# A change to a kernel

A Trainium2 kernel in raw Bass. Each change is traced through the code before it is run; then its result is given, and at the end why.

## The inputs

From the reference program:

~~~python
kernel_name = 'mk_perceiver_d2_seqx_r2_81bd69'
~~~

The reference program's inputs, by name, type and shape:

~~~text
x: float32 [4, 128, 512]
ctx_1024: float32 [4, 2048, 512]
mask_BxS2_bk0: bool [4, 2048]
L0_xattn_Wq: float32 [512, 512]
L0_xattn_bq: float32 [512]
L0_xattn_Wk: float32 [512, 512]
L0_xattn_bk: float32 [512]
L0_xattn_Wv: float32 [512, 512]
L0_xattn_bv: float32 [512]
L0_xattn_Wo: float32 [512, 512]
L0_xattn_bo: float32 [512]
L0_attn_mask: bool [1024, 1024]
L0_attn_Wq: float32 [512, 512]
L0_attn_bq: float32 [512]
L0_attn_Wk: float32 [512, 512]
L0_attn_bk: float32 [512]
L0_attn_Wv: float32 [512, 512]
L0_attn_bv: float32 [512]
L0_attn_Wo: float32 [512, 512]
L0_attn_bo: float32 [512]
L0_ffn_clip_x: float32 [1]
L0_ffn_clip_down: float32 [1]
L0_ffn_w_gate: float32 [1408, 512]
L0_ffn_w_up: float32 [1408, 512]
L0_ffn_w_down: float32 [512, 1408]
L1_xattn_ln_x_g: float32 [512]
L1_xattn_ln_x_b: float32 [512]
L1_xattn_ln_l_g: float32 [512]
L1_xattn_ln_l_b: float32 [512]
L1_xattn_Wq: float32 [512, 1024]
L1_xattn_Wkv: float32 [512, 2048]
L1_xattn_Wout: float32 [1024, 512]
L1_xattn_ln_o_g: float32 [512]
L1_xattn_ln_o_b: float32 [512]
L1_attn_W_qkv: float32 [1536, 512]
L1_attn_b_qkv: float32 [1536]
L1_ffn_w1: float32 [512, 2048]
L1_ffn_b1: float32 [2048]
L1_ffn_w2: float32 [2048, 512]
L1_ffn_b2: float32 [512]
~~~

## The kernel

This version passes the check below. Parts that the changes do not touch are left out, as marked.

~~~python
from contextlib import ExitStack
import concourse.bass as bass
from concourse import mybir
P = 128
B = 4
D = 512
KT = D // P
SKV = 2048
CH = 512
NCH = B * SKV // CH
H = 16
F0 = 1408
# ... lines 13 to 15 left out
BANK = 512
# ... lines 17 to 42 left out
    def sb(self, name, shape, dt=F32):
        return self.ctx.enter_context(self.nc.sbuf_tensor(f"{self.prefix}_{name}", shape, dt))
# ... lines 45 to 189 left out
def context_attention_0(nc, g, d):
    DH, HG, W = D // H, 4, 33
    UNITS = 8
# ... lines 193 to 195 left out
    with ExitStack() as ctx:
# ... lines 197 to 206 left out
        with ExitStack() as sub:
# ... lines 208 to 214 left out
            r = s.sb("r", [P, 4, 2 * BANK])
            p_hi, p_lo = s.sb("p_hi", [P, 4, 2 * BANK], F16), s.sb("p_lo", [P, 4, 2 * BANK], F16)
# ... lines 217 to 235 left out
            scores, neg_done, ln_done, exp_done = s.sem("scores"), s.sem("neg_done"), s.sem("ln_done"), s.sem("exp_done")
# ... lines 237 to 257 left out
            with nc.Block() as block:
# ... lines 259 to 323 left out
                def _(act):
# ... lines 325 to 338 left out
                    def below_zero(c, u):
# ... lines 340 to 347 left out
                        nc.scalar.activation(r[:, u % 4, :], r[:, u % 4, :], ACT.Exp, scale=-1.0)\
                            .then_inc(exp_done, 1)
# ... lines 350 to 374 left out
                def _(dve):
# ... lines 376 to 394 left out
                    def larger(c, u):
                        dve.wait_ge(exp_done, UNITS * c + u + 1)
# ... lines 397 to 449 left out
                def _(pe):
                    def project(c, n):
# ... lines 452 to 457 left out
                        elif n < 6:
# ... lines 459 to 462 left out
                        step = 0
                        for i, j in ((0, 0), (0, 1), (1, 0)):
                            for k in range(KT):
                                x = (c_hi, c_lo)[j][e]
                                if n < 4:
                                    mm = nc.tensor.matmul(out, wk[i][:, k, n * P:(n + 1) * P], x[:, k, :],
                                                          start=(step == 0), stop=(step == 11))
                                else:
                                    t = n - 4
                                    mm = nc.tensor.matmul(out, x[:, k, t * P:(t + 1) * P], wv[i][:, k, :],
                                                          start=(step == 0), stop=(step == 11))
                                step += 1
# ... lines 475 to 491 left out
                    def output(c, u):
# ... lines 493 to 498 left out
                        for h in range(8):
                            out = g.PS[:, O0 + half, h * W:(h + 1) * W]
                            for step, (p, v) in enumerate(((p_hi, v_hi), (p_lo, v_hi), (p_hi, v_lo))):
                                mm = nc.tensor.matmul(out, p[:, u % 4, h * P:(h + 1) * P],
                                                      v[e][:, t, 8 * half + h, :],
                                                      start=(u < 2 and h == 0 and step == 0),
                                                      stop=(u >= 6 and h == 7 and step == 2),
                                                      skip_group_check=True)
# ... lines 507 to 561 left out
def linear_attention_0(nc, g, d, qw):
    DH, HG, W = D // H, 4, 33
    with ExitStack() as ctx:
        m = Memory(nc, ctx, "l0")
        q, k, v = m.sb("q", [P, B, KT, HG * P]), m.sb("k", [P, KT, D]), m.sb("v", [P, B, H, W])
        with ExitStack() as sub:
# ... lines 568 to 574 left out
            product, neg_done, exp_done, pos_done, phi_done = s.sem("product"), s.sem("neg_done"), s.sem("exp_done"), s.sem("pos_done"), s.sem("phi_done")
# ... lines 576 to 582 left out
            with nc.Block() as block:
# ... lines 584 to 611 left out
                def _(act):
                    for n in range(2 * KT):
                        act.wait_ge(neg_done, n + 1)
                        nc.scalar.activation(ex[:, n, :], ex[:, n, :], ACT.Exp).then_inc(exp_done, 1)
                @block.vector
                def _(dve):
# ... lines 618 to 624 left out
                    def phi(n):
                        dve.wait_ge(pos_done, n + 1)
                        dve.wait_ge(exp_done, n + 1)
# ... lines 628 to 816 left out
def quantised_ffn_0(nc, g, d, qw):
    with ExitStack() as ctx:
# ... lines 819 to 849 left out
        ones, diag, sdb = m.sb("ones", [P, P]), m.sb("diag", [P, KT, P]), m.sb("sdb", [P, D])
        clip_exp, step, top_done, all_done = m.sem("clip_exp"), m.sem("step"), m.sem("top_done"), m.sem("all_done")
        zq_done, turned, copied_a, copied_v = m.sem("zq_done"), m.sem("turned"), m.sem("copied_a"), m.sem("copied_v")
        gates, ups, sil_done, h_done, hmax_done = m.sem("gates"), m.sem("ups"), m.sem("sil_done"), m.sem("h_done"), m.sem("hmax_done")
        ones_set, diag_done, spread, spread_out = m.sem("ones_set"), m.sem("diag_done"), m.sem("spread"), m.sem("spread_out")
        scale_done, hr_done, hc_done, hq_done = m.sem("scale_done"), m.sem("hr_done"), m.sem("hc_done"), m.sem("hq_done")
        downs, y_done, x_done = m.sem("downs"), m.sem("y_done"), m.sem("x_done")
        with nc.Block() as block:
            @block.gpsimd
            def _(pool):
                nc.gpsimd.memset(ones[:], 1.0).then_inc(ones_set, 1)
                hi, lo = g.next_weights[0]
                pool.wait_ge(diag_done, KT)
# ... lines 863 to 872 left out
            def _(act):
# ... lines 874 to 881 left out
                for i in range(FT0):
# ... lines 883 to 892 left out
                    elif i < 8:
# ... lines 894 to 903 left out
            def _(dve):
                count = [0]
                def one(ins):
                    ins.then_inc(step, 1)
                    count[0] += 1
                    dve.wait_ge(step, count[0])
                def act_scale(i):
# ... lines 911 to 914 left out
                    one(nc.vector.scalar_tensor_tensor(out=s_act[:, c], in0=g.PS[:, i, BANK - 1:BANK], scalar=1.0 / 127.0,
# ... lines 916 to 932 left out
                for k in range(KT):
                    nc.vector.tensor_scalar(diag[:, k, :], g.ident[:], sc["w_down"][:, k:k + 1], None, ALU.mult)\
                        .then_inc(diag_done, 1)
# ... lines 936 to 964 left out
            def _(pe):
                def over_partitions(i):
# ... lines 967 to 970 left out
                    nc.tensor.matmul(g.PS[:, i, BANK - 1:BANK], ones[0:1, :], peak[:, i:i + 1], start=True, stop=True)\
# ... lines 972 to 999 left out
                        pe.wait_ge(h_done, i - 3)
                    for k in range(KT):
                        mm = nc.tensor.matmul(g.PS[:, 4 + i % 4, :], q["w_up"][:, k, i * P:(i + 1) * P], zqT[:, k, :],
                                              start=(k == 0), stop=(k == KT - 1))
                    mm.then_inc(ups, 1)
                pe.wait_ge(ones_set, 1)
                pe.wait_ge(diag_done, KT)
                pe.wait_ge(sil_done, FT0)
                for k in range(KT):
                    mm = nc.tensor.matmul(g.PS[:, 3, k * P:(k + 1) * P], ones[:], diag[:, k, :], start=True, stop=True)
                mm.then_inc(spread, 1)
                for i in range(5):
                    if i >= 2:
                        pe.wait_ge(qw.copied, 2 * FT0 + i - 1)
                    qw.turn(g, pe, "w_down", i, (0, 2)[i % 2])
                over_partitions(1)
                for i in range(5, FT0):
                    if i >= 2:
                        pe.wait_ge(qw.copied, 2 * FT0 + i - 1)
                    qw.turn(g, pe, "w_down", i, (0, 2)[i % 2])
                pe.wait_ge(h_done, FT0)
                for b in range(B):
                    for i in range(FT0):
                        pe.wait_ge(hq_done, i + 1)
                        if b == 0:
                            pe.wait_ge(qw.copied, 2 * FT0 + i + 1)
                        mm = nc.tensor.matmul(g.PS[:, 4 + b, :], hq[:, i, b * P:(b + 1) * P], q["w_down"][:, i, :],
                                              start=(i == 0), stop=(i == FT0 - 1))
                    mm.then_inc(downs, 1)
def context_attention_1(nc, g, d):
    HF, DH, W = 2, 64, 65
    FT = H // HF
    NT = CH // P
    UNITS = 16
    GQ = 4
    RING, S0, O0 = 4, 4, 6
    NJ = NCH + 1
    TURN = UNITS - KT - 1
    SPREAD = (13, 5)
    RING_ORDER = []
    for j in range(NJ):
        for v in range(UNITS):
            if v % 2 == 0 and (j >= 1 or v >= 2):
                RING_ORDER.append(("plain", j if v else j - 1, v - 2 if v else H - 2))
                RING_ORDER.append(("plain", j if v else j - 1, v - 1 if v else H - 1))
            if j >= 1 and v == SPREAD[0]:
                RING_ORDER += [("tops", j, 0), ("tops", j, 1)]
            if j >= 2 and v == SPREAD[1]:
                RING_ORDER += [("tops", j - 1, 2), ("tops", j - 1, 3)]
            RING_ORDER.append(("values", j, v // 2) if v % 2 else ("keys", j, v // 2))
            if TURN <= v < TURN + KT and j < NCH:
                RING_ORDER.append(("turn", j, v - TURN))
    RING_ORDER += [("plain", NCH, H - 2), ("plain", NCH, H - 1), ("tops", NCH, 2), ("tops", NCH, 3)]
    PLACE = {use: n for n, use in enumerate(RING_ORDER)}
    def ring_bank(kind, j, n):
        return PLACE[(kind, j, n)] % RING
    def side_of(v):
        return v % 2
    def tile_of(v):
        return (v % 8) // 2
    def group_of(v):
        return v // 8
    def batch_at(j, t):
        return batch_of(j - 1) if j >= 1 else t
    def diags_by(j, gp):
        return 2 * B + 2 * (j - 1) + gp + 1 if j >= 1 else B * (gp + 1)
    def sums_by(j, gp, side):
        return B * GQ + 4 * (j - 1) + 2 * gp + side + 1
    with ExitStack() as ctx:
        acc = Memory(nc, ctx, "a1").sb("acc", [P, B, H, W])
        weights_in = Memory(nc, ctx, "a1").sem("weights_in")
        wo, wqk = [g.next[:, 2 * i:2 * i + 2, :].rearrange("p i n -> p (i n)").bitcast(F32) for i in range(2)]
        wo, wqk = wo.rearrange("p (k n) -> p k n", k=FT), wqk.rearrange("p (k n) -> p k n", k=KT)
        loop = ctx.enter_context(ExitStack())
        m_ = Memory(nc, loop, "a1")
        q_hi, q_lo = m_.sb("q_hi", [P, B, FT, P], F16), m_.sb("q_lo", [P, B, FT, P], F16)
        top = m_.sb("top", [P, B, H])
        x_hi = [m_.sb(f"x_hi{i}", [P, KT, CH], F16) for i in range(2)]
        x_lo = [m_.sb(f"x_lo{i}", [P, KT, CH], F16) for i in range(2)]
        gx, bx, maskc = m_.sb("gx", [P, KT]), m_.sb("bx", [P, KT]), m_.sb("maskc", [P, NCH * NT])
        negones, ident2 = m_.sb("negones", [P, P], BF16), m_.sb("ident2", [P, DH], BF16)
        wk, wv = [[w[:].rearrange("p (k n) -> p k n", k=KT) for w in halves] for halves in g.next_weights]
        with ExitStack() as sub:
            s = Memory(nc, sub, "a1q")
            lT, wq, wq_in = s.sb("lT", [P, KT, D]), s.sb("wq", [P, KT, H * DH]), s.sem("wq_in")
            z, gl, bl = s.sb("z", [P, B, D]), s.sb("gl", [P, KT]), s.sb("bl", [P, KT])
            cols, mask8 = s.sb("cols", [P, 2, KT]), s.sb("mask8", [P, NCH * NT], U8)
            affine_in, cols_in, made = s.sem("affine_in"), s.sem("cols_in"), s.sem("made")
            layer_norm(nc, g, "a1in", g.x, z, lT, affine=(gl, bl), ready=(affine_in, 32), twice=True,
                       loads=[(gl[:], d["L1x_gl"], affine_in), (bl[:], d["L1x_bl"], affine_in),
                              (wq[:].rearrange("p k n -> p (k n)"), d["L1x_wq"], wq_in),
                              (cols[:, 0, :], d["L1x_gx"], cols_in), (cols[:, 1, :], d["L1x_bx"], cols_in),
                              (mask8[:], d["maskcol"], cols_in)])
            qf = s.sb("qf", [P, FT, D])
            product, q_done = s.sem("product"), s.sem("q_done")
            hi_done, lo_done, x_hi_done, x_lo_done = (s.sem("hi_done"), s.sem("lo_done"), s.sem("x_hi_done"),
                                                      s.sem("x_lo_done"))
            with nc.Block() as block:
# ... lines 1098 to 1101 left out
                def _(pe):
                    pe.wait_ge(wq_in, 16)
                    for f in range(FT):
# ... lines 1105 to 1108 left out
                    pe.wait_ge(hi_done, FT)
                    idle_matmuls(nc, g, 40)
                @block.scalar
                def _(act):
                    for f in range(FT):
# ... lines 1114 to 1119 left out
                @block.vector
                def _(dve):
                    nc.vector.memset(negones[:], -1.0).then_inc(made, 1)
                    nc.vector.tensor_tensor(ident2[:], g.identb[:, 0:DH], g.identb[:, DH:P], ALU.add).then_inc(made, 1)
                    dve.wait_ge(cols_in, 48)
                    nc.vector.tensor_scalar(gx[:], cols[:, 0, :], X_SCALE, None, ALU.mult).then_inc(made, 1)
                    nc.vector.tensor_scalar(bx[:], cols[:, 1, :], X_SCALE, None, ALU.mult).then_inc(made, 1)
                    nc.vector.tensor_scalar(maskc[:], mask8[:], -MASKED, MASKED, ALU.mult, ALU.add).then_inc(made, 1)
                    dve.wait_ge(x_hi_done, 1)
                    nc.vector.scalar_tensor_tensor(out=x_lo[0][:].rearrange("p k n -> p (k n)"),
                                                   in0=lT[:].rearrange("p k n -> p (k n)"), scalar=X_SCALE,
                                                   in1=x_hi[0][:].rearrange("p k n -> p (k n)"), op0=ALU.mult,
                                                   op1=ALU.subtract).then_inc(x_lo_done, 1)
                    for f in range(FT):
                        dve.wait_ge(hi_done, f + 1)
                        nc.vector.tensor_tensor(q_lo[:, :, f, :], qf[:, f, :].rearrange("p (b n) -> p b n", b=B),
                                                q_hi[:, :, f, :], ALU.subtract).then_inc(lo_done, 1)
        def mm_keys(out, e, f):
            step = 0
            for i, j in ((0, 0), (0, 1), (1, 0)):
                for k in range(KT):
                    mm = nc.tensor.matmul(out, wk[i][:, k, f * P:(f + 1) * P], (x_hi, x_lo)[j][e][:, k, :],
                                          start=(step == 0), stop=(step == 11))
                    step += 1
            return mm
        def mm_values(out, e, t, group):
            step = 0
            for i, j in ((0, 0), (0, 1), (1, 0)):
                for k in range(KT):
                    mm = nc.tensor.matmul(out, (x_hi, x_lo)[j][e][:, k, t * P:(t + 1) * P],
                                          wv[i][:, k, group * BANK:(group + 1) * BANK],
                                          start=(step == 0), stop=(step == 11))
                    step += 1
            return mm
        with ExitStack() as sub:
            s = Memory(nc, sub, "a1c")
            cf = s.sb("cf", [P, NT, D])
            mask8 = [s.sb(f"mask8{i}", [P, CH], U8) for i in range(2)]
            maskr = [s.sb(f"maskr{i}", [P, CH], BF16) for i in range(2)]
            junk = s.sb("junk", [P, CH], BF16)
            xf = s.sb("xf", [P, 2, CH])
            k_hi = [s.sb(f"k_hi{i}", [P, FT, CH], F16) for i in range(2)]
            k_lo = [s.sb(f"k_lo{i}", [P, FT, CH], F16) for i in range(2)]
            v_hi = [s.sb(f"v_hi{i}", [P, NT, H, W], F16) for i in range(2)]
            v_lo = [s.sb(f"v_lo{i}", [P, NT, H, W], F16) for i in range(2)]
            pf, neg = s.sb("pf", [P, 2, BANK]), s.sb("neg", [P, 2, 2, BANK], BF16)
            p_hi, p_lo = s.sb("p_hi", [P, 4, BANK], F16), s.sb("p_lo", [P, 4, BANK], F16)
            diag = [s.sb(f"diag{i}", [P, FT, 2, DH], BF16) for i in range(2)]
            topb, topx = s.sb("topb", [P, 2, FT], BF16), s.sb("topx", [P, 2, FT], BF16)
            diag0 = [s.sb(f"diag0{b}", [P, FT, 2, DH], BF16) for b in range(B)]
            topb0, topx0 = s.sb("topb0", [P, 2, B, FT], BF16), s.sb("topx0", [P, 2, B, FT], BF16)
            ctop0 = s.sb("ctop0", [P, B, H])
            ctop, drop, alpha = s.sb("ctop", [P, H]), s.sb("drop", [P, 2, H]), s.sb("alpha", [P, 2, H])
            stats, mv, veps = s.sb("stats", [P, NT, 6]), s.sb("mv", [P, NT, 2]), s.sb("veps", [P, NT])
            lnv, y0, t1, t2, t3 = (s.sb(n, [P, NT]) for n in ("lnv", "y0", "t1", "t2", "t3"))
            rstd, nmr = s.sb("rstd", [P, NT]), s.sb("nmr", [P, NT])
            def half(h):
                return slice((h % 2) * DH, (h % 2 + 1) * DH)
            def build_diag(diagonal, tops, fs):
                n = fs.stop - fs.start
                return nc.vector.tensor_tensor(
                    diagonal[:, fs, :, :], ident2[:].unsqueeze(1).unsqueeze(1).to_broadcast([P, n, 2, DH]),
                    tops[:, :, fs].rearrange("p a f -> p f a").unsqueeze(3).to_broadcast([P, n, 2, DH]), ALU.mult)
            loaded, mask_in = s.sem("loaded"), [s.sem("mask_in0"), s.sem("mask_in1")]
            stats_done, aggr_done, var_done, ln_done, y0_done = (s.sem(n) for n in (
                "stats_done", "aggr_done", "var_done", "ln_done", "y0_done"))
            newton, z_done, turned, x_done, x_hi_done, x_lo_done = (s.sem(n) for n in (
                "newton", "z_done", "turned", "x_done", "x_hi_done", "x_lo_done"))
            k_product, k_hi_done, k_lo_done = s.sem("k_product"), s.sem("k_hi_done"), s.sem("k_lo_done")
            v_product, v_hi_done, v_lo_done = s.sem("v_product"), s.sem("v_hi_done"), s.sem("v_lo_done")
            plain, maskr_done, ctop_done = s.sem("plain"), s.sem("maskr_done"), s.sem("ctop_done")
            topb_done, drop_done, top_done, diag_done, alpha_done = (s.sem(n) for n in (
                "topb_done", "drop_done", "top_done", "diag_done", "alpha_done"))
            scores, exp_done, p_hi_done, p_lo_done = s.sem("scores"), s.sem("exp_done"), s.sem("p_hi_done"), s.sem("p_lo_done")
            outputs, scaled, acc_done = s.sem("outputs"), s.sem("scaled"), s.sem("acc_done")
            topx_in, side_done, ones_set = s.sem("topx_in"), s.sem("side_done"), s.sem("ones_set")
            spread, neg_done, based = s.sem("spread"), s.sem("neg_done"), s.sem("based")
            with nc.Block() as block:
                @block.sync
                def _(sp):
                    def load_context(c):
                        if c >= NCH:
                            return
                        if c >= 1:
                            sp.wait_ge(turned, 4 * c)
                        sp.dma_start(cf[:].rearrange("p t n -> p (t n)"), d["ctx"][c]).then_inc(loaded, 16)
                        if c >= 2:
                            sp.wait_ge(maskr_done, c - 1)
                        sp.dma_start(mask8[c % 2][:], d["maskrow"][c].broadcast_to([P, CH]))\
                            .then_inc(mask_in[c % 2], 16)
                    def tops(j, gp):
                        if j >= NJ:
                            return
                        fs = slice(4 * gp, 4 * gp + 4)
                        sp.wait_ge(topb_done, GQ * j + 2 * gp + 2)
                        if j >= 2:
                            sp.wait_ge(diag_done, diags_by(j - 1, gp))
# ... lines 1217 to 1225 left out
                    tops(0, 0)
                    load_context(1)
                    for j in range(NJ):
                        tops(j, 1)
                        tops(j + 1, 0)
                        load_context(j + 2)
                    sp.wait_ge(v_product, 8 * NJ)
                    sp.dma_start(wo, d["L1x_wo"].rearrange("p (k n) -> p k n", k=FT)).then_inc(weights_in, 16)
# ... lines 1234 to 1236 left out
                def _(pool):
# ... lines 1238 to 1261 left out
                    for j in range(NJ):
                        for v in range(UNITS):
                            pool.wait_ge(exp_done, UNITS * j + v + 1)
                            if j >= 1 or v >= 4:
                                pool.wait_ge(outputs, UNITS * j + v - 3)
                            nc.gpsimd.tensor_scalar(p_hi[:, v % 4, :], pf[:, v % 2, :], 1.0, 0.0, ALU.mult, ALU.add)\
# ... lines 1268 to 1275 left out
                def _(act):
# ... lines 1277 to 1282 left out
                    def evacuate(j, v):
                        e, n = j % 2, v // 2
                        if v % 2 == 0:
                            act.wait_ge(k_product, FT * j + n + 1)
# ... lines 1287 to 1291 left out
                            act.wait_ge(v_product, 8 * j + n + 1)
                            if j >= 2:
                                act.wait_ge(outputs, UNITS * (j - 1))
                            t, gp = n % NT, n // NT
                            nc.scalar.activation(v_hi[e][:, t, 8 * gp:8 * gp + 8, 0:DH],
                                                 g.PS[:, ring_bank("values", j, n), :].rearrange("p (h n) -> p h n", h=8),
                                                 ACT.Copy, scale=UNSCALE).then_inc(v_hi_done, 1)
                    def inverse_root(c):
                        act.wait_ge(var_done, c + 1)
                        nc.scalar.activation(lnv[:], veps[:], ACT.Ln).then_inc(ln_done, 1)
                        act.wait_ge(ln_done, c + 1)
                        nc.scalar.activation(y0[:], lnv[:], ACT.Exp, scale=-0.5).then_inc(y0_done, 1)
                    def shrink(j):
                        act.wait_ge(drop_done, GQ * j)
                        nc.scalar.activation(alpha[:, j % 2, :], drop[:, j % 2, :], ACT.Exp).then_inc(alpha_done, 1)
                    def probability(j, v):
                        act.wait_ge(scores, UNITS * j + v + 1)
                        if j >= 1 or v >= 2:
                            act.wait_ge(p_lo_done, UNITS * j + v - 1)
                        if j == 0:
                            nc.scalar.activation(pf[:, v % 2, :], g.PS[:, S0 + v % 2, :], ACT.Exp).then_inc(exp_done, 1)
                        else:
                            at = (j - 1) * NT + tile_of(v)
                            nc.scalar.activation(pf[:, v % 2, :], g.PS[:, S0 + v % 2, :], ACT.Exp,
                                                 bias=maskc[:, at:at + 1]).then_inc(exp_done, 1)
                    def keep_tops(j, gp):
                        for side in range(2):
                            act.wait_ge(spread, 4 * (j - 1) + 2 * gp + side + 1)
                            nc.scalar.copy(neg[:, gp, side, :], g.PS[:, ring_bank("tops", j, 2 * gp + side), :])\
                                .then_inc(neg_done, 1)
                    def base(j, v):
                        gp, side = group_of(v), side_of(v)
                        act.wait_ge(neg_done, 4 * (j - 1) + 2 * gp + side + 1)
                        act.wait_ge(exp_done, UNITS * j + v - 1)
                        nc.scalar.copy(g.PS[:, S0 + side, :], neg[:, gp, side, :]).then_inc(based, 1)
                    nc.scalar.preload_act_table_set(LN_EXP_SET)
                    inverse_root(0)
                    for v in range(UNITS):
                        evacuate(0, v)
                        if TURN <= v < TURN + KT:
                            context_f32(0, v - TURN)
                    for j in range(NJ):
# ... lines 1334 to 1343 stand in the diff
                            if j + 1 < NJ and v >= UNITS - 2:
                                base(j + 1, v + 2 - UNITS)
                            elif j >= 1 and v < UNITS - 2:
                                base(j, v + 2)
                            if j + 1 < NCH and v == 8:
                                inverse_root(j + 1)
                            if j >= 1 and v == 5:
                                shrink(j)
                        if j + 1 < NJ:
                            evacuate(j + 1, UNITS - 1)
                @block.vector
                def _(dve):
                    def moments(c, t):
                        if t == 0:
                            dve.wait_ge(loaded, 16 * (c + 1))
                        if c >= 1:
                            dve.wait_ge(aggr_done, NT * (c - 1) + t + 1)
                        nc.vector.bn_stats(stats[:, t, :], cf[:, t, :]).then_inc(stats_done, 1)
                        if t < NT - 1:
                            return
                        for t in range(NT):
                            dve.wait_ge(stats_done, NT * c + t + 1)
                            if c >= 1:
                                dve.wait_ge(newton, 5 * c)
                            nc.vector.bn_aggr(mv[:, t, :], stats[:, t, :]).then_inc(aggr_done, 1)
                        dve.wait_ge(aggr_done, NT * (c + 1))
                        nc.vector.tensor_scalar(veps[:], mv[:, :, 1], EPS, None, ALU.add).then_inc(var_done, 1)
                    def newton_step(c):
                        dve.wait_ge(y0_done, c + 1)
                        if c >= 1:
                            dve.wait_ge(z_done, NT * c)
                        nc.vector.tensor_tensor(t1[:], veps[:], y0[:], ALU.mult).then_inc(newton, 1)
                        dve.wait_ge(newton, 5 * c + 1)
                        nc.vector.tensor_tensor(t2[:], t1[:], y0[:], ALU.mult).then_inc(newton, 1)
                        dve.wait_ge(newton, 5 * c + 2)
                        nc.vector.tensor_scalar(t3[:], t2[:], -0.5, 1.5, ALU.mult, ALU.add).then_inc(newton, 1)
                        dve.wait_ge(newton, 5 * c + 3)
                        nc.vector.tensor_tensor(rstd[:], y0[:], t3[:], ALU.mult).then_inc(newton, 1)
                        dve.wait_ge(newton, 5 * c + 4)
                        nc.vector.scalar_tensor_tensor(out=nmr[:], in0=mv[:, :, 0], scalar=-1.0, in1=rstd[:],
                                                       op0=ALU.mult, op1=ALU.mult).then_inc(newton, 1)
                    def context_lo(c, k):
                        dve.wait_ge(x_hi_done, KT * c + k + 1)
                        e = (c + 1) % 2
                        nc.vector.tensor_tensor(x_lo[e][:, k, :], xf[:, k % 2, :], x_hi[e][:, k, :], ALU.subtract)\
                            .then_inc(x_lo_done, 1)
                    def split_lo(j, v):
                        e, n = j % 2, v // 2
                        if v % 2 == 0:
                            dve.wait_ge(k_hi_done, FT * j + n + 1)
# ... lines 1394 to 1404 left out
                    def chunk_top(j, f):
# ... lines 1406 to 1408 left out
                        for h in (2 * f, 2 * f + 1):
                            dve.wait_ge(plain, H * j + h + 1)
                            bank = ring_bank("plain", j, h)
# ... lines 1412 to 1454 left out
                    def new_diag(j, gp):
                        fs = slice(4 * gp, 4 * gp + 4)
                        dve.wait_ge(topx_in, 64 * (2 * j + gp + 1))
                        if j == 0:
                            for b in range(B):
                                build_diag(diag0[b], topx0[:, :, b, :], fs).then_inc(diag_done, 1)
# ... lines 1461 to 1463 left out
                        build_diag(diag[j % 2], topx, fs).then_inc(diag_done, 1)
                    def p_low(j, v):
                        dve.wait_ge(p_hi_done, UNITS * j + v + 1)
                        nc.vector.tensor_tensor(p_lo[:, v % 4, :], pf[:, v % 2, :], p_hi[:, v % 4, :], ALU.subtract)\
# ... lines 1468 to 1505 left out
                    for j in range(NJ):
                        for v in range(UNITS):
                            if j + 1 < NJ and v >= 1:
# ... lines 1509 to 1519 left out
                            elif j >= 1:
                                p_low(j - 1, UNITS - 1)
                            if v == 0:
                                after_period(j, FT)
                            elif v % 2 == 0 and j + 1 < NJ:
# ... lines 1525 to 1527 left out
                            if v == 11 and j + 1 < NJ:
# ... lines 1529 to 1537 left out
                        if j + 1 < NJ:
# ... lines 1539 to 1543 left out
                def _(pe):
                    def freed(kind, j, n):
# ... lines 1546 to 1548 left out
                        kind, j, n = RING_ORDER[at]
                        if kind == "turn":
                            pe.wait_ge(x_done, KT * j + n + 1)
                        elif kind == "keys":
                            pe.wait_ge(k_lo_done, FT * j + n + 1)
                        elif kind == "values":
                            pe.wait_ge(v_lo_done, 8 * j + n + 1)
                        elif kind == "tops":
# ... lines 1557 to 1565 left out
                            mm = nc.tensor.transpose(g.PS[:, bank, t * P:(t + 1) * P],
                                                     cf[:, t, k * P:(k + 1) * P], g.ident[:])
                        mm.then_inc(turned, 1)
                    def plain_scores(j, f):
                        pe.wait_ge(k_hi_done, FT * j + f + 1)
                        for h in (2 * f, 2 * f + 1):
                            freed("plain", j, h)
                        if j == 0:
                            for b in range(B):
                                at = slice(b * P, (b + 1) * P)
                                for h in (2 * f, 2 * f + 1):
                                    mm = nc.tensor.matmul(g.PS[:, ring_bank("plain", 0, h), at], q_hi[half(h), b, f, :],
                                                          k_hi[0][half(h), f, at], start=True, stop=True)
                                    if b == B - 1:
                                        mm.then_inc(plain, 1)
                            return
                        for h in (2 * f, 2 * f + 1):
                            nc.tensor.matmul(g.PS[:, ring_bank("plain", j, h), :], q_hi[half(h), batch_at(j, 0), f, :],
                                             k_hi[j % 2][half(h), f, :], start=True, stop=True).then_inc(plain, 1)
                    def project(j, v):
                        e, n = j % 2, v // 2
                        if v == 0 and j >= 1:
                            pe.wait_ge(x_lo_done, KT * j)
                        if v % 2 == 0:
                            freed("keys", j, n)
                            mm_keys(g.PS[:, ring_bank("keys", j, n), :], e, n).then_inc(k_product, 1)
                        else:
                            freed("values", j, n)
                            mm_values(g.PS[:, ring_bank("values", j, n), :], e, n % NT, n // NT).then_inc(v_product, 1)
                        if TURN <= v < TURN + KT and j < NCH:
                            turn(j, v - TURN)
                    def spread_tops(j, gp):
                        pe.wait_ge(diag_done, diags_by(j, gp))
                        for side in range(2):
                            r = half(side)
                            freed("tops", j, 2 * gp + side)
                            nc.tensor.matmul(g.PS[:, ring_bank("tops", j, 2 * gp + side), :], negones[r, :],
                                             diag[j % 2][r, 4 * gp:4 * gp + 4, :, :].rearrange("p f a n -> p (f a n)"),
                                             start=True, stop=True).then_inc(spread, 1)
                    def score(j, v):
                        gp, t, e = group_of(v), tile_of(v), j % 2
                        if v % 8 == 0:
                            pe.wait_ge(k_lo_done, FT * j + 4 * gp + 4)
                        b = batch_at(j, t)
                        if j == 0:
                            if v % 8 == 0:
                                pe.wait_ge(diag_done, diags_by(0, gp))
                            if v >= 2:
                                pe.wait_ge(exp_done, v)
                            for side in range(2):
                                r = half(side)
                                nc.tensor.matmul(g.PS[:, S0 + side, :], negones[r, :],
                                                 diag0[t][r, 4 * gp:4 * gp + 4, :, :].rearrange("p f a n -> p (f a n)"),
                                                 start=True, stop=False)
                        else:
                            pe.wait_ge(based, UNITS * (j - 1) + v + 2)
                        for i in range(4):
                            f = 4 * gp + i
                            for step, (k, q) in enumerate(((k_hi, q_hi), (k_hi, q_lo), (k_lo, q_hi))):
                                for side in range(2):
                                    r = half(side)
                                    mm = nc.tensor.matmul(g.PS[:, S0 + side, i * P:(i + 1) * P],
                                                          k[e][r, f, t * P:(t + 1) * P], q[r, b, f, :], start=False,
                                                          stop=(step == 2 and i == 3), skip_group_check=(j >= 1))
                                    if step == 2 and i == 3:
                                        mm.then_inc(scores, 1)
                    def output(j, v):
                        t, gp, side = tile_of(v), group_of(v), side_of(v)
                        pe.wait_ge(v_lo_done, 8 * j + NT * gp + t + 1)
                        if j == 0:
                            first, last = True, True
                            if v >= 2:
                                pe.wait_ge(acc_done, v - 1)
                        else:
                            first, last = t == 0, t == NT - 1
                            if t == 0 and gp == 1:
                                pe.wait_ge(acc_done, sums_by(j, 0, side))
                            elif t == 0 and j >= 2:
                                pe.wait_ge(acc_done, sums_by(j - 1, 1, side))
                            elif t == 0:
                                pe.wait_ge(acc_done, B * GQ - 1 + side)
                        pe.wait_ge(p_lo_done, UNITS * j + v + 1)
                        for i in range(4):
                            h = 8 * gp + 2 * i + side
                            for step, (p, val) in enumerate(((p_hi, v_hi), (p_lo, v_hi), (p_hi, v_lo))):
                                mm = nc.tensor.matmul(g.PS[:, O0 + side, i * W:(i + 1) * W], p[:, v % 4, i * P:(i + 1) * P],
                                                      val[j % 2][:, t, h, :], start=(first and i == 0 and step == 0),
                                                      stop=(last and i == 3 and step == 2), skip_group_check=True)
                        mm.then_inc(outputs, 1)
                    LAG = 3
                    pe.wait_ge(ones_set, 4)
                    for v in range(UNITS):
                        if v % 2 == 0 and v >= 2:
                            plain_scores(0, v // 2 - 1)
                        project(0, v)
                    for j in range(NJ):
                        for v in range(UNITS):
                            if v % 2 == 0:
                                score(j, v)
                                if v == 0:
                                    plain_scores(j, FT - 1)
                                elif j + 1 < NJ:
                                    plain_scores(j + 1, v // 2 - 1)
                            if j + 1 < NJ and v == SPREAD[0]:
                                spread_tops(j + 1, 0)
                            if j >= 1 and v == SPREAD[1]:
                                spread_tops(j, 1)
                            if v >= LAG:
                                output(j, v - LAG)
                            elif j >= 1:
                                output(j - 1, UNITS - LAG + v)
                            if j + 1 < NJ:
                                project(j + 1, v)
                    for v in range(UNITS - LAG, UNITS):
                        output(NCH, v)
        loop.close()
        latents_tail(nc, g, d, acc, wo, wqk, weights_in)
def latents_tail(nc, g, d, acc, wo, wqk, weights_in):
    DHX, WX, FT = 64, 65, 8
    DH, HG, W = D // H, 4, 33
    N = B * KT
    RING = (5, 6, 7, 0, 1, 2)
    SCORES, TURNS, OUTS = (5, 6, 7), (3, 4), (0, 1, 2)
    with ExitStack() as ctx:
        s = Memory(nc, ctx, "lt")
        a, aT = s.sb("a", [P, B, H * DHX]), s.sb("aT", [P, FT, D])
        go, bo, bias, wv = s.sb("go", [P, D]), s.sb("bo", [P, D]), s.sb("bias", [P, 3 * D]), s.sb("wv", [P, KT, D])
        cs, sn = s.sb("cs", [P, DH // 2]), s.sb("sn", [P, DH // 2])
        rec, warm = s.sb("rec", [P, B, H]), s.sb("warm", [P, 1])
        o, z, zT = s.sb("o", [P, B, D]), s.sb("z", [P, 2, D]), s.sb("zT", [P, KT, D])
        ostats, omv, oveps = s.sb("ostats", [P, B, 6]), s.sb("omv", [P, B, 2]), s.sb("oveps", [P, B])
        ostd, orstd = s.sb("ostd", [P, B]), s.sb("orstd", [P, B])
        xstats, xmv, xveps = s.sb("xstats", [P, B, 6]), s.sb("xmv", [P, B, 2]), s.sb("xveps", [P, B])
        xstd, xrstd = s.sb("xstd", [P, B]), s.sb("xrstd", [P, B])
        raw, ta, tb = s.sb("raw", [P, 2, 2, D]), s.sb("ta", [P, 2, D]), s.sb("tb", [P, 2, D])
        rot, kd, v = s.sb("rot", [P, 2, 2, D]), s.sb("kd", [P, B, KT, HG * P]), s.sb("v", [P, B, H, W])
        top, srec = s.sb("top", [P, N, HG]), s.sb("srec", [P, B, H])
        p, pT = a[:, 0:2, :].rearrange("p b (i n) -> p (b i) n", i=2), a[:, 2:4, :].rearrange("p b (i n) -> p (b i) n", i=2)
        qT, y = aT[:, 0:KT, :], aT[:, KT:2 * KT, :].rearrange("p k (i n) -> p (k i) n", i=2)
        rows_in, wv_in, cleared, ones_set = (s.sem(n) for n in ("rows_in", "wv_in", "cleared", "ones_set"))
        rec_done, a_done, a_turned, aT_done = (s.sem(n) for n in ("rec_done", "a_done", "a_turned", "aT_done"))
        product, o_done, base_done = s.sem("product"), s.sem("o_done"), s.sem("base_done")
        ostats_done, omv_done, ovar_done, ostd_done, orstd_done, oz_done, og_done = (s.sem(n) for n in (
            "ostats_done", "omv_done", "ovar_done", "ostd_done", "orstd_done", "oz_done", "og_done"))
        x_done, xstats_done, xmv_done, xvar_done, xstd_done, xrstd_done, z_done = (s.sem(n) for n in (
            "x_done", "xstats_done", "xmv_done", "xvar_done", "xstd_done", "xrstd_done", "z_done"))
        z_turned, zT_done, projected, based = (s.sem(n) for n in ("z_turned", "zT_done", "projected", "based"))
        q_parts, k_parts, q_rot, k_rot = (s.sem(n) for n in ("q_parts", "k_parts", "q_rot", "k_rot"))
        q_turned, k_turned, q_out, k_out, warmed = (s.sem(n) for n in ("q_turned", "k_turned", "q_out", "k_out", "warmed"))
        scores, top_done, less_done, exp_done = (s.sem(n) for n in ("scores", "top_done", "less_done", "exp_done"))
# ... lines 1716 to 1736 left out
        with nc.Block() as block:
# ... lines 1738 to 1760 left out
            def _(pe):
# ... lines 1762 to 1770 left out
                def out_product(b):
# ... lines 1772 to 1776 left out
                    for k in range(FT):
                        mm = nc.tensor.matmul(g.PS[:, 3 + b % 2, :], aT[:, k, tokens(b)], wo[:, k, :],
                                              start=(k == 0), stop=(k == FT - 1))
# ... lines 1780 to 1825 left out
                def turn_p(n):
                    pe.wait_ge(exp_done, n + 1)
                    if n == 0:
                        pe.wait_ge(q_out, B)
                    elif n == 1:
# ... lines 1831 to 1837 left out
                def output(n):
# ... lines 1839 to 1842 left out
                    elif f % 2 == 0:
# ... lines 1844 to 1876 left out
            def _(act):
# ... lines 1878 to 1920 left out
                for n in range(N + 1):
                    if n < N:
                        act.wait_ge(less_done, n + 1)
                        nc.scalar.activation(p[:, n % 4, :], p[:, n % 4, :], ACT.Exp).then_inc(exp_done, 1)
# ... lines 1925 to 2172 left out
def program(nc, d, out):
    SPENT.clear()
    with ExitStack() as ctx:
# ... lines 2176 to 2178 left out
        g.PS = ctx.enter_context(nc.psum_tensor("PS", [P, 8, BANK], F32))
# ... lines 2180 to 2272 left out
~~~

## The check

Each version is built for the chip and then run in the instruction-level simulator with its race detector on. The run must end, and the outputs must be finite and agree with the reference within bounds. A version can fail by a data race, a semaphore race, a deadlock, NaN or inf, wrong values, a read of memory that it has not written, or a refusal by the build. The simulator fills memory that was never written with NaN and refuses most reads of bytes that still belong to an earlier tile. The race detector takes semaphore waits and drains, with what follows from them, as order. Queue order serves between TensorE's matmuls and transposes, except in the row-tile case below; on another engine it does not order a compute instruction's write after an earlier compute instruction's read, whatever the distance. It also counts as data races, when nothing orders them, two engines on one PSUM bank and 32-partition quadrant, reads included; two matmuls from different row tiles of one tiling mode into one bank and quadrant; and two Pool instructions in which different Q7 cores both read or both write the same 16 partitions, the cores being counted from each operand's start partition. A wait on an engine's compute instruction covers its earlier compute instructions. Most reads of SBUF or PSUM bytes last written under another tensor's name are refused, padding included.

## Change 1, to the kernel above

~~~diff
--- before.py
+++ after.py
@@ -1334,10 +1334,6 @@
                         for v in range(UNITS):
                             if j + 1 < NJ and v >= 1:
                                 evacuate(j + 1, v - 1)
-                            if j + 1 < NJ and v == SPREAD[0]:
-                                keep_tops(j + 1, 0)
-                            if j >= 1 and v == SPREAD[1]:
-                                keep_tops(j, 1)
                             if j + 1 < NCH and v > TURN:
                                 context_f32(j + 1, v - TURN - 1)
                             probability(j, v)
~~~

### Trace

1. The diff has one hunk, in the scalar queue's main loop. It removes both calls of `keep_tops`: `keep_tops(j + 1, 0)` at `v == SPREAD[0]` = 13, and `keep_tops(j, 1)` at `v == SPREAD[1]` = 5 for `j >= 1`. The things touched are the waits on `spread`, reads of the `("tops", ...)` ring banks, writes of `neg[:, gp, side, :]`, and increments of `neg_done`. The definition of `keep_tops` stays, uncalled.

2. What leaves with the block: `act.wait_ge(spread, 4 * (j - 1) + 2 * gp + side + 1)`, and `nc.scalar.copy(neg[:, gp, side, :], g.PS[:, ring_bank("tops", j, 2 * gp + side), :]).then_inc(neg_done, 1)`. In the passing code each call adds 2 to `neg_done`. For `j = 1`, group 0 gives 1 and 2, and group 1 gives 3 and 4.

3. Who waits on `neg_done`? In `base(j, v)` stands `act.wait_ge(neg_done, 4 * (j - 1) + 2 * gp + side + 1)`. The first call comes at j = 0, v = UNITS - 2 = 14, through `if j + 1 < NJ and v >= UNITS - 2: base(j + 1, v + 2 - UNITS)`. NCH = 4 * 2048 / 512 = 16 and NJ = 17, so the branch is taken: `base(1, 0)`. There gp = 0, side = 0, and the threshold is 4 * 0 + 0 + 0 + 1 = 1.

4. Could another line raise `neg_done`? The semaphore is made in this function by `s.sem("neg_done")`. In the printed lines of this block its only `then_inc` is in `keep_tops`. Left-out lines of other queues exist (Pool 1238 to 1261, Vector 1412 to 1454 and 1468 to 1505, PE 1557 to 1565). The passing code's thresholds run 1, 2, 3, 4 for j = 1, exactly the four copies of `keep_tops` for that period. If an unseen line added to it as well, a wait could be met without its copy. The counting therefore leaves no room for a second source. The `neg_done` names in `context_attention_0` and `linear_attention_0` belong to other functions' own semaphores.

5. Does the scalar queue reach that wait? For j = 0, v = 0 to 13 it runs `evacuate(1, v - 1)`, `context_f32` and `probability(0, v)`. `base` is not called for v < 14 because `elif j >= 1` is false at j = 0. `probability(0, v)` waits for `scores` at v + 1, which `score` on PE supplies for j = 0 without `based`. PE at v = 13 issues `spread_tops(1, 0)`, which waits for `diag_done` and for `freed("tops", 1, 0)`.

6. Can the failure come earlier, at ring reuse? `freed` looks up the ring's earlier occupant, and for a "tops" occupant the branch `elif kind == "tops":` has its wait left out. It would plausibly be a wait on `neg_done`, since that copy is the only printed read of the bank. If so, PE stops at the first ring use four places after `("tops", 1, 0)`. RING_ORDER at j = 1, v = 13 puts the two tops, then values(1, 6). At v = 14 come two plain entries, then keys(1, 7). The plain entry at distance four is the second one after values, so PE would stop around v = 14 in `plain_scores`. That is also a hang, not a different class.

7. If the left-out wait were something else, would a race come first? Nothing reads the tops banks any more in the printed lines, so overwriting those of `("tops", 1, 0)` and `("tops", 1, 1)` by the next matmuls there, each from the same row tile, would be TensorE after TensorE, ordered by the queue. `neg` is no longer written, and its only printed reader is `nc.scalar.copy(g.PS[:, S0 + side, :], neg[:, gp, side, :])` in `base`. Does that read NaN? It stands behind the `neg_done` wait on the same queue, so it is never issued.

8. What follows the stall? Scalar stops at j = 0, v = 14 in `base(1, 0)` with `neg_done` = 0 against 1. PE's `score(1, 0)` waits for `based` >= 16 * 0 + 0 + 2 = 2, and gets none. Pool waits for `exp_done` 16 at `pool.wait_ge(exp_done, UNITS * j + v + 1)` for j = 0, v = 15, since `probability(0, 15)` comes after the stalled call. Vector's `p_low` waits for `p_hi_done` in turn. Nobody can release scalar.

9. Does the build object first? No operand, shape or allocation changes; an unused Python function and a semaphore waited on but never raised are no illegal operand. If the build's own analysis finds the stall, that is the same class.

10. Weighing: the certain fault on every schedule is the wait on `neg_done` >= 1 with no increment left. The read of the unwritten `neg` lies behind it. The unprinted `freed` line only decides which queue stops first. The forecast is a deadlock.

Verdict before the run: it deadlocks (chance of passing: 1 in 100).

### Result

The version deadlocked.

~~~text
DeadlockException: Deadlock detected!
simulate(): machine quiescent with 5 timeline(s) still parked — deadlock:
  Core 0: ACT is stuck at I-13184 (EventSemaphore, just before kernel.py:1326): a1c_neg_done (Sem159) is 0 and must be >= 1. Nothing found on this core adds to it.
  Core 0: PE is stuck at I-20142 (EventSemaphore, just before kernel.py:1579): a1c_neg_done (Sem159) is 0 and must be >= 1. Nothing found on this core adds to it.
  Core 0: PL is stuck at I-11997 (EventSemaphore, just before kernel.py:1267): a1c_exp_done (Sem149) is 15 and must be >= 16. ACT I-13193 (Activation, kernel.py:1312) would add 1, but comes 6 instructions after I-13184, where ACT is stuck; 256 more instructions would add to it.
  Core 0: SP is stuck at I-11674 (DMACopy, kernel.py:1205): a1c_turned (Sem130) is 7 and must be >= 8. PE I-20177 (Matmult, kernel.py:1562) would add 1, but comes 31 instructions after I-20142, where PE is stuck; 56 more instructions would add to it.
  Core 0: DVE is stuck at I-16020 (EventSemaphore, just before kernel.py:1413): a1c_plain (Sem140) is 28 and must be >= 29. PE I-20143 (Matmult, kernel.py:1579) would add 1, but comes 1 instruction after I-20142, where PE is stuck; 243 more instructions would add to it.
~~~

## Why change 1 failed

Another version passed the same check. Against the failing version (the hunks that bear on the fault; 5 others are left out):

~~~diff
--- before.py
+++ after.py
@@ -1334,12 +1336,16 @@
                         for v in range(UNITS):
                             if j + 1 < NJ and v >= 1:
                                 evacuate(j + 1, v - 1)
+                            if j + 1 < NCH and v == SPREAD[0]:
+                                keep_tops(j + 1, 0)
+                            if 1 <= j < NCH and v == SPREAD[1]:
+                                keep_tops(j, 1)
                             if j + 1 < NCH and v > TURN:
                                 context_f32(j + 1, v - TURN - 1)
                             probability(j, v)
-                            if j + 1 < NJ and v >= UNITS - 2:
+                            if j + 1 < NCH and v >= UNITS - 2:
                                 base(j + 1, v + 2 - UNITS)
-                            elif j >= 1 and v < UNITS - 2:
+                            elif 1 <= j < NCH and v < UNITS - 2:
                                 base(j, v + 2)
                             if j + 1 < NCH and v == 8:
                                 inverse_root(j + 1)
~~~

The diff removes both calls of `keep_tops`, and with them the only increments of `neg_done`: `.then_inc(neg_done, 1)` on the copy into `neg`. The waits on it remain. The scalar queue runs period j = 0 up to v = 14. There `probability(0, 14)` brings `exp_done` to 15, and `base(1, 0)` waits for `neg_done` at 4 * 0 + 0 + 0 + 1 = 1. The message shows ACT there, with 0, and "Nothing found on this core adds to it".

PE stops on the same semaphore in `plain_scores(1, 6)`. The wait itself lies in unprinted lines of `freed`. `("plain", 1, 12)` comes four places after `("tops", 1, 0)` and reuses its bank. The others follow: `plain` is at 16 + 12 = 28, `turned` at 4 + 3 = 7, and Pool needs the 16th `exp_done`.

The printed hunk of the passing version puts both calls back, under `j + 1 < NCH` and `1 <= j < NCH`, and limits `base` to the same periods. Every remaining wait then has its copy, which cures the fault.

The deciding rule comes from the code and the message: a wait with no increment left never ends. A chip would be harmed too (not run): the Trainium skill's page on debugging hangs names an unsatisfiable set of semaphore waits as a usual cause.

The trace in hindsight. The forecast was right. Steps 2 to 4 decided it: lost increments, threshold 1, no other source; the message settles the doubt about unseen increments.

Step 5 is false in "For j = 0, v = 0 to 13 it runs `evacuate(1, v - 1)`": the guard needs `v >= 1`, so it runs from v = 1. The same sentence is false for `context_f32`: its guard is `v > TURN`, with TURN = 11, so it runs only from v = 12.

Step 6 is false in "The plain entry at distance four is the second one after values": it left out `("turn", 1, 2)`, since 11 <= 13 < 15. The first plain entry, h = 12, is at distance four. Its guess about `freed` rested on a left-out line, and the message confirms it.

Step 8 is false in "Vector's `p_low` waits for `p_hi_done` in turn": DVE is parked on `a1c_plain` >= 29. PE parked before reaching `score(1, 0)`.

To carry over. When a change removes calls of a helper that increments a semaphore, list every remaining wait on that semaphore, bank-reuse waits included, and check that some other increment still reaches the first threshold.
